# Sign-weight convolution, spectral deformable convolution and output convolution over image batches

A Trainium2 kernel in raw Bass, and a series of changes to it. Each change is traced through the code, then its result is given.

The kernel works on 32 images of 32 channels in NQ = 8 groups of four. For each group the stages l0, fft, index and back run on sp, pe, act and dve, and the function walk interleaves them with NU = 17 units of six gather slots. In a unit pool gathers table rows, dve weights and sums them, pe transposes and multiplies, and act empties PSUM into deform, which sp stores to def_d for the back stages. The tile u is reused by the stages, and the front and back PSUM banks alternate in pairs. Counting semaphores order the engines: sp adds one to stage_open for every stage body it finishes, and each transfer adds 16 to its semaphore.

## The inputs

The reference program's inputs, by name, type and shape:

~~~text
x: float32 [32, 32, 56, 56]
L0_conv_w: float32 [32, 32, 3, 3]
L0_conv_gamma: float32 [32]
L0_conv_beta: float32 [32]
L0_conv_bn_mean: float32 [32]
L0_conv_bn_var: float32 [32]
L1_conv_wp_a: float32 [18, 32, 3, 3]
L1_conv_bp_a: float32 [18]
L1_conv_wc_a: float32 [32, 32, 3, 3]
L1_conv_w1_a: float32 [32, 32, 1, 1]
L1_conv_b1_a: float32 [32]
L1_conv_wp_p: float32 [18, 32, 3, 3]
L1_conv_bp_p: float32 [18]
L1_conv_wc_p: float32 [32, 32, 3, 3]
L1_conv_w1_p: float32 [32, 32, 1, 1]
L1_conv_b1_p: float32 [32]
L1_conv_w0: float32 [32, 32, 5, 5]
L1_conv_b0: float32 [32]
~~~

## The kernel

This version passes the check below. Parts that the changes do not touch are left out, as marked.

~~~python
import numpy as np
import concourse.bass as bass
from concourse import mybir
from contextlib import ExitStack
F32 = mybir.dt.float32
BF16 = mybir.dt.bfloat16
U32 = mybir.dt.uint32
ALU = mybir.AluOpType
ACT = mybir.ActivationFunctionType
AX = mybir.AxisListType
B, C, H, W = 32, 32, 56, 56
KW = W // 2 + 1
IMG = H * W
TAPS = 9
NB = 2
QB = 4
NQ = B // QB
PB = 2
PH = PB * H
ZP = 60
PO = ZP + H
SPX = H * KW
QPX = QB * SPX
T = -(-QPX // 128)
NK = NB * T
SLOTS = 6
NU = NK // SLOTS
HALF = SLOTS // 2
OFF = 2 * TAPS
PT = OFF + C
ROW = KW * C
TX, TY = H + 1, KW + 1
CELLS = TX * TY
CELL = 4 * C
CG = 4
NG = C // CG
RB = 7
RFILLS = H // RB
RPX = RB * W
EPS_GN = 1e-5
EPS_SPEC = 1e-8
LEVELS = 15.0
MAGIC = float(2 ** 23)
PI = float(np.pi)
TWO_PI_HI = 6.28125
TWO_PI_LO = float(2 * np.pi - 6.28125)
PI_BELOW = 3.1415925
L0_FILLS = RFILLS
KWG = -(-KW // 4)
OFILLS = 3
FFT_FILLS = 8 + 4 + NB * (KWG + OFILLS)
FRONT_FILLS = L0_FILLS + 2 * FFT_FILLS
WCOLS = W + 1
W_CUTS = [round(i * WCOLS / 16) for i in range(17)]
BACK_FILLS = NG // 2 + NG // 2 + 16 + RFILLS
DVE_L0, DVE_FFT, DVE_IDX, DVE_BACK = 21, 13, 13, 9
ACT_FFT, ACT_BACK = 1, 2
def build(nc, a):
    x_rows = a["x"].rearrange("b c h w -> (b c) (h w)")
    out_rows = a["out"].rearrange("b c h w -> (b c) (h w)")
    x1_d = nc.dram_tensor("x1_d", (B * C, IMG), F32, kind="Internal").ap()
    xg_d = nc.dram_tensor("xg_d", (B, C, H, W), F32, kind="Internal").ap()
    table_d = nc.dram_tensor("table_d", (2 * NB * QB * CELLS, CELL), F32, kind="Internal").ap()
    off_d = nc.dram_tensor("off_d", (NB, 128 * T, OFF), F32, kind="Internal").ap()
    point_d = nc.dram_tensor("point_d", (NB, B * H, ROW), F32, kind="Internal").ap()
    def_d = nc.dram_tensor("def_d", (NB, 128 * T * C), F32, kind="Internal").ap()
    table_v = table_d.rearrange("(s x y) k -> s x y k", s=2 * NB * QB, x=TX)
    ctx = ExitStack()
    with ctx:
        def sb(name, shape, dt=F32):
            return ctx.enter_context(nc.sbuf_tensor(name, shape, dt))
        def sem(name):
            return ctx.enter_context(nc.semaphore(name))
# ... lines 74 to 101 left out
        US = 27400
        u = sb("u", [128, US])
        def areas():
            at = [0]
            def take(parts, n):
                at[0] += n
                assert at[0] <= US, at[0]
                return u[0:parts, at[0] - n:at[0]]
            return take
# ... lines 111 to 127 left out
        n_w1, n_w0 = (take(128, T * OFF).rearrange("p (t o) -> p t o", t=T) for _ in range(2))
        n_id = take(128, T * TAPS).rearrange("p (t o) -> p t o", t=T)
        take = areas()
        k_am, k_ph, k_k, k_sn, k_cs = (take(PH, 2 * ROW) for _ in range(5))
        k_ri = take(PH, 2 * ROW).rearrange("p (r g n) -> p r g n", r=2, g=NG)
        k_y = take(CG * KW, NG * 2 * PH).rearrange("p (g n) -> p g n", g=NG)
        k_a = take(PH, 60 * C).rearrange("p (w c) -> p w c", w=60)
        k_z = take(128, PB * 60 * WCOLS).rearrange("p (b h w) -> p b h w", b=PB, h=60)
        k_x = take(PB * C, IMG)
        front = [ctx.enter_context(nc.psum_tensor(f"front{i}", [128, 512], F32)) for i in range(2)]
        back = [ctx.enter_context(nc.psum_tensor(f"back{i}", [128, 512], F32)) for i in range(2)]
        ps_xt = [ctx.enter_context(nc.psum_tensor(f"ps_xt{i}", [128, 512], F32)) for i in range(HALF)]
        ps_def = ctx.enter_context(nc.psum_tensor("ps_def", [128, 512], F32))
        consts_in = sem("consts_in")
        setup_out = sem("setup_out")
        zeros_ready = sem("zeros_ready")
        turn = [sem("pool_turn"), sem("dve_turn")]
        zeroed = sem("zeroed")
        setup_dve = sem("setup_dve")
        setup_act = sem("setup_act")
        setup_sum = sem("setup_sum")
        stage_open = sem("stage_open")
        front_full = [sem(f"front_full{i}") for i in range(2)]
        front_free = [sem(f"front_free{i}") for i in range(2)]
        back_full = [sem(f"back_full{i}") for i in range(2)]
        back_free = [sem(f"back_free{i}") for i in range(2)]
        x_in = sem("x_in")
        var_ready = sem("var_ready")
        std_ready = sem("std_ready")
# ... lines 157 to 196 left out
        def_out = sem("def_out")
        def wait(eng, s, n):
            if not (isinstance(n, int) and n <= 0):
                eng.wait_ge(s, n)
        def chained(eng, s, per, inst):
            n = [0]
            def link(ins=None):
                if ins is None:
                    assert n[0] == per, (s, n[0], per)
                    return
                n[0] += 1
                ins.then_inc(s, 1)
                eng.wait_ge(s, inst * per + n[0])
            return link
        FIRST_STAGES = 4
        def stage_no(q, name):
            order = {"index1": 0, "back0": 1, "back1": 2, "l0": 3, "fft0": 4, "fft1": 5, "index0": 6}
            n = order[name]
            if isinstance(q, int) and q < 0:
                return {"l0": 0, "fft0": 1, "fft1": 2, "index0": 3}[name]
            if isinstance(q, int) and q == 0:
                return FIRST_STAGES + (0 if name == "index1" else n - 2)
            return q * 7 + (FIRST_STAGES + 5 - 7) + n
        def fft_base(f, pr):
            return f * (FRONT_FILLS // 2) + L0_FILLS // 2 + pr * (FFT_FILLS // 2)
        def back_base(m):
            return m * (BACK_FILLS // 2)
        def full(eng, ring, base0, n):
            wait(eng, (front_full if ring is front else back_full)[n % 2], base0 + n // 2 + 1)
            return ring[n % 2]
        def free(eng, ring, base0, n):
            wait(eng, (front_free if ring is front else back_free)[n % 2], base0 + n // 2)
            return ring[n % 2]
        FX, FK = 0, 8
        FZ = [12, 12 + KWG + OFILLS]
        FO = [12 + KWG, 12 + 2 * KWG + OFILLS]
        BY, BA, BZ, BO = 0, NG // 2, NG, NG + 16
        O_CUTS = [0, 10, 20, KW]
        def walk(q, has_back, has_front, mid, stage):
# ... lines 236 to 248 left out
            while n < NU:
                m = n
                while m not in pieces and m not in (NU // 2 - 1, NU // 2, NU - 2, NU - 1):
                    m += 1
                mid(q, n, m + 1 - n)
                for name, f, step in pieces.get(m, []):
                    stage(name, f, step, stage_no(q, name))
                n = m + 1
        def program(eng, mid, stage):
# ... lines 258 to 260 left out
            if eng is not None:
                mid.start()
            walk(0, False, True, mid, stage)
            with (eng or nc.sync).Fori(1, NQ - 1) as q:
                walk(q, True, True, mid, stage)
            walk(NQ - 1, True, False, mid, stage)
            for pr in range(2):
                for s in range(3):
                    stage(f"back{pr}", NQ - 1, s, 7 * (NQ - 1) + 5 + pr)
        block = ctx.enter_context(nc.Block())
        @block.gpsimd
        def _(pool):
            pool.wait_ge(zeroed, NB * QB * 16)
            with pool.Fori(0, NQ) as q:
                with pool.Fori(0, NU) as g:
                    for s in range(SLOTS):
                        pool.wait_ge(idx_ready, q * NK + g * SLOTS + s + 1)
                        pool.sem_inc(turn[0], 1)
                        for n in range(TAPS):
                            pool.indirect_dma_start(
                                gath[:, s, n * CELL:(n + 1) * CELL], None, table_d[:, :],
                                bass.IndirectOffsetOnAxis(idx_slot[:, s, n:n + 1], 0)).then_inc(gathered[s], 16)
        @block.sync
        def _(sp):
            loads = [(f1, "f1"), (f2, "f2"), (i1, "i1"), (i2, "i2"), (ident, "ident"), (base, "base"),
                     (mask, "mask"), (cell0, "cell0"), (cell_sum, "cell_sum"), (w_off, "w_off"), (b_off, "b_off"), (w_def, "w_def"),
                     (w5, "w5"), (b5, "b5"), (bnp, "bnp")]
            for tile, name in loads:
                sl = tuple(slice(None) for _ in tile.shape)
                sp.dma_start(tile[sl], a[name]).then_inc(consts_in, 16)
            sp.dma_start(l_x[:, 0:TAPS * 128], a["w_l0"]).then_inc(consts_in, 16)
            sp.wait_ge(zeros_ready, 1)
            half = NB * QB
            z = l_t[0:half, 0:TY * 2 * C].rearrange("p (y k) -> p y k", y=TY)
            sp.dma_start(table_v[0:half, 0, :, 0:2 * C], z).then_inc(setup_out, 16)
            sp.dma_start(table_v[0:half, H, :, 2 * C:4 * C], z).then_inc(setup_out, 16)
            zt = zeros[0:TX, :].rearrange("p (y k) -> p y k", y=TY)
            for i in range(half):
                sp.dma_start(table_v[half + i], zt).then_inc(zeroed, 16)
            pad = (128 * T - QPX)
            sp.dma_start(off_d[:, QPX:, :], l_t[0:NB * pad, 0:OFF].rearrange("p o -> p o")).then_inc(setup_out, 16)
            sp.wait_ge(setup_out, 48)
            def stage(name, f, step, no):
                if step:
                    return
                if name == "l0":
                    if isinstance(f, int) and f == 0:
                        sp.wait_ge(setup_sum, 1)
                    sp.dma_start(l_x, x_rows[bass.ds(f * 128, 128), :]).then_inc(x_in, 16)
                    sp.wait_ge(x1_ready, f * RFILLS + RFILLS)
                    sp.dma_start(x1_d[bass.ds(f * 128, 128), :], l_x).then_inc(l0_out, 16)
                    sp.wait_ge(xg_ready, f + 1)
                    sp.dma_start(xg_d[bass.ds(f * QB, QB)].rearrange("b c h w -> (b c) (h w)"), l_t)\
                        .then_inc(l0_out, 16)
                    sp.wait_ge(l0_out, f * 32 + 32)
                    if isinstance(f, int) and f == 0:
                        sp.wait_ge(zeroed, NB * QB * 16)
                elif name[:3] == "fft":
                    pr = int(name[3])
# ... lines 320 to 325 left out
                    for br in range(NB):
                        sp.wait_ge(map_ready[br], m + 1)
                        for b in range(PB):
                            for half in range(2):
                                for par in range(2):
                                    lo = (par + 1) * C
                                    src = s_map[br][b * H:(b + 1) * H, lo:lo + (TY // 2) * 2 * C]
                                    dst = table_v[bass.ds((f % 2) * (NB * QB) + (br * QB + pr * PB + b), 1), 1 - half:1 - half + H, par::2,
                                                  half * 2 * C:(half + 1) * 2 * C]
                                    sp.dma_start(dst.rearrange("s x y k -> (s x) y k"),
# ... lines 336 to 346 left out
                                         s_pt[br][b * ZP:b * ZP + H]).then_inc(spec_out, 16)
                    per = 16 * (NB * 8 + NB * 4)
                    sp.wait_ge(spec_out, m * per + per)
                elif name[:5] == "index":
                    br = int(name[5])
                    i = f * 2 + br
                    sp.dma_start(n_off, off_d[br].rearrange("(p t) o -> p t o", t=T)).then_inc(off_in, 16)
                    sp.wait_ge(index_done, i + 1)
                else:
                    pr = int(name[4])
                    m = f * 2 + pr
                    r0 = f * (QB * H) + pr * PH
                    wait(sp, def_out, f * 32 + 32)
                    sp.dma_start(k_am[:, 0:ROW], point_d[0, bass.ds(r0, PH), :]).then_inc(parts_in, 16)
                    sp.dma_start(k_ph[:, ROW:], point_d[1, bass.ds(r0, PH), :]).then_inc(parts_in, 16)
                    lo = pr * PB * SPX * C
                    for br, dst in ((0, k_am[:, ROW:]), (1, k_ph[:, 0:ROW])):
                        sp.dma_start(dst, def_d[br, lo:lo + PH * ROW].rearrange("(p n) -> p n", p=PH))\
                            .then_inc(parts_in, 16)
                    rows = f * 128 + pr * PB * C
                    sp.dma_start(k_x, x1_d[bass.ds(rows, PB * C), :]).then_inc(x1_in, 16)
                    last = BO + RFILLS - 1
                    sp.wait_ge(back_free[last % 2], back_base(m) + last // 2 + 1)
                    sp.dma_start(out_rows[bass.ds(rows, PB * C), :], k_x).then_inc(out_stored, 16)
                    sp.wait_ge(out_stored, m * 16 + 16)
                sp.sem_inc(stage_open, 1)
            def store_deform(q, br):
                sp.wait_ge(def_ready, q * (2 * NU) + (br + 1) * (NU))
                sp.dma_start(def_d[br].rearrange("(p n) -> p n", p=128),
                             deform[:, br * T:(br + 1) * T, :].rearrange("p t c -> p (t c)")).then_inc(def_out, 16)
            def mid(q, g, n):
                if isinstance(g, int) and g == NU - 1:
                    store_deform(q, 0)
                    store_deform(q, 1)
            mid.start = lambda: None
            for name in ("l0", "fft0", "fft1", "index0"):
                stage(name, 0, 0, 0)
            walk(0, False, True, mid, stage)
            with sp.Fori(1, NQ - 1) as q:
                walk(q, True, True, mid, stage)
            walk(NQ - 1, True, False, mid, stage)
            for pr in range(2):
                stage(f"back{pr}", NQ - 1, 0, 0)
        @block.tensor
        def _(pe):
            pe.wait_ge(consts_in, 16 * 16)
            pe.wait_ge(setup_dve, 1)
            nc.tensor.matmul(ps_def[:, 0:1], ones[:, :], small[:, 0:1], start=True, stop=True)\
                .then_inc(setup_sum, 1)
            def chunk_loop(q, g, br_of):
                for h in range(2):
                    unit = (q * NU + g) * 2 + h
                    for j in range(HALF):
                        k = (q * NU + g) * SLOTS + (h * HALF + j)
                        pe.wait_ge(xo_ready, k + 1)
                        wait(pe, xt_ready, k + 1 - HALF)
                        for t in range(3):
                            ins = nc.tensor.transpose(ps_xt[j][0:3 * C, t * 128:(t + 1) * 128],
                                                      xo[:, j, t * 3 * C:(t + 1) * 3 * C], ident[:, :])
                        ins.then_inc(xt_full, 1)
                    wait(pe, def_ready, unit)
                    for j in range(HALF):
                        k = (q * NU + g) * SLOTS + (h * HALF + j)
                        br = br_of(h)
                        pe.wait_ge(xt_ready, k + 1)
                        for t in range(3):
                            ins = nc.tensor.matmul(ps_def[:, j * C:(j + 1) * C], xo_t[:, j, t * 128:(t + 1) * 128],
                                                   w_def[:, br, t, :], start=(t == 0), stop=(t == 2))
                    ins.then_inc(def_full, 1)
            def mid(q, g0, n):
                br = [int(g0 > NU // 2)] * 2 if g0 != NU // 2 else [0, 1]
                if n == 1:
                    chunk_loop(q, g0, lambda h: br[h])
                else:
                    with pe.Fori(g0, g0 + n) as g:
                        chunk_loop(q, g, lambda h: br[h])
            mid.start = lambda: None
            def stage(name, f, step, no):
                if step == 0 and name[:5] != "index":
                    wait(pe, stage_open, no)
                if name == "l0":
                    if step == 1:
                        return
                    b0 = f * (FRONT_FILLS // 2)
                    pe.wait_ge(quant_ready, f + 1)
                    for r in range(RFILLS):
                        bank = free(pe, front, b0, r)
                        for tap in range(TAPS):
                            dh, dw = divmod(tap, 3)
                            ins = nc.tensor.matmul(bank[:, 0:RPX], sign_w[:, tap, :],
                                                   l_q[:, r * RB + dh:(r + 1) * RB + dh, dw:dw + W],
                                                   start=(tap == 0), stop=(tap == TAPS - 1))
                        ins.then_inc(front_full[r % 2], 1)
                elif name[:3] == "fft":
                    pr = int(name[3])
                    m = f * 2 + pr
                    b0 = fft_base(f, pr)
                    if step == 0:
                        pe.wait_ge(xg_in, m * 32 + 32)
                        for i in range(8):
                            bank = free(pe, front, b0, FX + i)
                            for j in range(4):
                                cp = (i % 4) * 4 + j
# ... lines 450 to 452 left out
                            ins.then_inc(front_full[(FX + i) % 2], 1)
                        pe.wait_ge(g_ready, m * 8 + 8)
                        for i in range(4):
                            bank = free(pe, front, b0, FK + i)
# ... lines 457 to 464 left out
                    for br in range(NB):
                        pe.wait_ge(map_ready[br], m + 1)
                        for i in range(KWG):
                            bank = free(pe, front, b0, FZ[br] + i)
# ... lines 469 to 472 left out
                            ins.then_inc(front_full[(FZ[br] + i) % 2], 1)
                        pe.wait_ge(z_ready, m * (NB * KWG) + (br + 1) * KWG)
                        for i in range(OFILLS):
                            bank = free(pe, front, b0, FO[br] + i)
# ... lines 477 to 483 left out
                elif name[:4] == "back":
# ... lines 485 to 487 left out
                    if step == 1:
                        pe.wait_ge(mix_ready, m + 1)
                        for i in range(NG // 2):
                            bank = free(pe, back, b0, BY + i)
# ... lines 492 to 497 left out
                            ins.then_inc(back_full[(BY + i) % 2], 1)
                        pe.wait_ge(y_ready, m * (NG // 2) + NG // 2)
                        for i in range(NG // 2):
                            bank = free(pe, back, b0, BA + i)
# ... lines 502 to 507 left out
                            ins.then_inc(back_full[(BA + i) % 2], 1)
                        pe.wait_ge(a5_ready, m * (NG // 2) + NG // 2)
                        for i in range(16):
                            bank = free(pe, back, b0, BZ + i)
                            for w0 in range(W_CUTS[i], W_CUTS[i + 1]):
                                j = w0 - W_CUTS[i]
# ... lines 514 to 516 left out
                            ins.then_inc(back_full[(BZ + i) % 2], 1)
                    if step == 2:
                        pe.wait_ge(z5_ready, m * 16 + 16)
                        for r in range(RFILLS):
                            bank = free(pe, back, b0, BO + r)
                            for b in range(PB):
                                for dh in range(5):
                                    for s in range(2):
                                        ins = nc.tensor.matmul(
                                            bank[b * C:(b + 1) * C, 0:RPX], w5[:, dh, s, :],
                                            k_z[:, b, r * RB + dh:(r + 1) * RB + dh, s:s + W],
                                            start=(dh == 0 and s == 0), stop=(dh == 4 and s == 1))
                            ins.then_inc(back_full[(BO + r) % 2], 1)
            program(pe, mid, stage)
        @block.scalar
        def _(act):
            cp = lambda out, in_: nc.scalar.activation(out, in_, ACT.Copy)
            act.wait_ge(consts_in, 16 * 16)
            nc.scalar.activation(sign_w[:, :, :].rearrange("p t o -> p (t o)"), l_x[:, 0:TAPS * 128], ACT.Sign)
            nc.scalar.activation(l_t[:, 1920:1920 + TAPS * 128], l_x[:, 0:TAPS * 128], ACT.Abs).then_inc(setup_act, 1)
            act.wait_ge(setup_dve, 1)
            nc.scalar.activation(small[:, 3:4], small[:, 2:3], ACT.Sqrt).then_inc(setup_act, 1)
            def chunk_loop(q, g):
                for h in range(2):
                    unit = (q * NU + g) * 2 + h
                    for j in range(HALF):
                        k = (q * NU + g) * SLOTS + (h * HALF + j)
                        act.wait_ge(xt_full, k + 1)
                        wait(act, def_full, unit)
                        cp(xo_t[:, j, :], ps_xt[j][0:3 * C, 0:3 * 128]).then_inc(xt_ready, 1)
                    act.wait_ge(def_full, unit + 1)
                    if isinstance(g, int):
                        dst = deform[:, g * SLOTS + h * HALF:g * SLOTS + (h + 1) * HALF, :]
                    else:
                        dst = deform[:, bass.ds(g * SLOTS + h * HALF, HALF), :]
                    cp(dst, ps_def[:, 0:HALF * C].rearrange("p (k c) -> p k c", k=HALF)).then_inc(def_ready, 1)
            def mid(q, g0, n):
                if g0 == 0:
                    wait(act, def_out, q * 32)
                if n == 1:
                    chunk_loop(q, g0)
                else:
                    with act.Fori(g0, g0 + n) as g:
                        chunk_loop(q, g)
            mid.start = lambda: None
            def stage(name, f, step, no):
                if step == 0 and name[:5] != "index":
                    wait(act, stage_open, no)
                if name == "l0":
                    if step == 0:
                        act.wait_ge(var_ready, f * 2 + 1)
                        nc.scalar.activation(small[:, 6:7], small[:, 5:6], ACT.Sqrt).then_inc(std_ready, 1)
                        b0 = f * (FRONT_FILLS // 2)
                        for r in range(RFILLS):
                            bank = full(act, front, b0, r)
                            wait(act, x1_ready, f * RFILLS + (r - 1))
                            nc.scalar.activation(l_s[:, r % 2, :], bank[:, 0:RPX], ACT.Relu, bias=bn_bias[:, :],
                                                 scale=bn_scale[:, :]).then_inc(bn_ready, 1)
                            act.wait_ge(bn_ready, f * RFILLS + r + 1)
                            act.sem_inc(front_free[r % 2], 1)
                        return
                    act.wait_ge(var_ready, f * 2 + 2)
                    nc.scalar.activation(small[:, 6:7], small[:, 5:6], ACT.Sqrt).then_inc(std_ready, 1)
                elif name[:3] == "fft":
                    pr = int(name[3])
                    m = f * 2 + pr
                    b0 = fft_base(f, pr)
                    if step == 0:
                        link = chained(act, achain_fft, ACT_FFT, m)
                        for i in range(8):
# ... lines 587 to 621 left out
                elif name[:4] == "back":
# ... lines 623 to 633 left out
                    if step == 1:
                        for i in range(NG // 2):
# ... lines 636 to 638 left out
                            act.wait_ge(y_ready, m * (NG // 2) + i + 1)
                            act.sem_inc(back_free[(BY + i) % 2], 1)
                        for i in range(NG // 2):
                            bank = full(act, back, b0, BA + i)
                            nc.scalar.activation(
                                k_a[:, 2:2 + W, 2 * CG * i:2 * CG * (i + 1)].rearrange("p w (g c) -> p g w c", g=2),
                                bank[0:PH, 0:2 * CG * W].rearrange("p (g w c) -> p g w c", g=2, w=W),
                                ACT.Abs).then_inc(a5_ready, 1)
                            act.wait_ge(a5_ready, m * (NG // 2) + i + 1)
                            act.sem_inc(back_free[(BA + i) % 2], 1)
                        for i in range(16):
                            bank = full(act, back, b0, BZ + i)
                            w0, w1 = W_CUTS[i], W_CUTS[i + 1]
                            cp(k_z[:, :, 2:2 + H, w0:w1].rearrange("p b h w -> p w b h"),
                               bank[:, 0:(w1 - w0) * PH].rearrange("p (w b h) -> p w b h", w=w1 - w0, b=PB))\
                                .then_inc(z5_ready, 1)
                            act.wait_ge(z5_ready, m * 16 + i + 1)
                            act.sem_inc(back_free[(BZ + i) % 2], 1)
            program(act, mid, stage)
        @block.vector
        def _(dve):
            v = nc.vector
            dve.wait_ge(setup_act, 1)
            v.memset(zeros, 0.0)
            v.memset(l_t[:, 0:1500 + 420], 0.0).then_inc(zeros_ready, 1)
            v.memset(ones[:, :], 1.0)
            v.tensor_reduce(small[:, 0:1], l_t[:, 1920:1920 + TAPS * 128], AX.X, ALU.add)
            v.tensor_scalar(small[:, 2:3], bnp[:, 3:4], 1e-5, None, ALU.add).then_inc(setup_dve, 1)
            dve.wait_ge(setup_act, 2)
            n = [1]
            def step1(ins):
                n[0] += 1
                ins.then_inc(setup_dve, 1)
                dve.wait_ge(setup_dve, n[0])
            step1(v.reciprocal(small[:, 4:5], small[:, 3:4]))
            step1(v.tensor_scalar(small[:, 7:8], small[:, 4:5], small[:, 4:5], small[:, 2:3], ALU.mult, ALU.mult))
            step1(v.tensor_scalar(small[:, 7:8], small[:, 7:8], -0.5, 1.5, ALU.mult, ALU.add))
            step1(v.tensor_scalar(small[:, 4:5], small[:, 4:5], small[:, 7:8], bnp[:, 0:1], ALU.mult, ALU.mult))
            step1(v.tensor_scalar(small[:, 7:8], bnp[:, 2:3], small[:, 4:5], None, ALU.mult))
            step1(v.tensor_tensor(bn_bias[:, :], bnp[:, 1:2], small[:, 7:8], ALU.subtract))
            dve.wait_ge(setup_sum, 1)
            step1(v.tensor_scalar(bn_scale[:, :], ps_def[:, 0:1], small[:, 4:5],
                                  1.0 / (QB * C * C * TAPS) / LEVELS, ALU.mult, ALU.mult))
            def chunk_loop(q, g, prefetch):
                for s in range(SLOTS):
                    j = s % HALF
                    k = (q * NU + g) * SLOTS + s
                    dve.wait_ge(gathered[s], (q * NU + g) * (16 * TAPS) + 16 * TAPS)
                    if isinstance(g, int):
                        wk = wgt[:, g * SLOTS + s, :, :].rearrange("p n k -> p (n k)")
                    else:
                        wk = wgt[:, bass.ds(g * SLOTS + s, 1), :, :].rearrange("p a n k -> p (a n k)")
                    rows = gath[:, s, :].rearrange("p (n c) -> p n c", c=C)
                    v.tensor_tensor(rows, rows, wk.unsqueeze(2).broadcast_to([128, 4 * TAPS, C]), ALU.mult)\
                        .then_inc(weighted, 1)
                    dve.wait_ge(weighted, k + 1)
                    wait(dve, xt_full, k + 1 - HALF)
                    v.tensor_reduce(xo[:, j, :].rearrange("p (n c) -> p n c", c=C),
                                    gath[:, s, :].rearrange("p (n k c) -> p n c k", k=4, c=C), AX.X, ALU.add)\
                        .then_inc(xo_ready, 1)
                    if prefetch:
                        dve.wait_ge(xo_ready, k + 1)
                        fill_slot(s, prefetch(g) + s if isinstance(g, int) else g * SLOTS + (SLOTS + s))
            def fill_slot(s, k):
                src = idx_all[:, k, :] if isinstance(k, int) else idx_all[:, bass.ds(k, 1), :].rearrange(
                    "p a n -> p (a n)")
                v.tensor_copy(idx_slot[:, s, :], src).then_inc(idx_ready, 1)
            def mid(q, g0, n):
                if n == 1:
                    last = isinstance(q, int) and q == NQ - 1 and g0 == NU - 1
                    chunk_loop(q, g0, None if last else (lambda g: (g + 1) % NU * SLOTS))
                else:
                    with dve.Fori(g0, g0 + n) as g:
                        chunk_loop(q, g, lambda g: None)
            def start():
                for s in range(SLOTS):
                    fill_slot(s, s)
            mid.start = start
            def rstd(link, n_th, f):
                dve.sem_inc(turn[1], 1)
                link(v.bn_aggr(small[:, 10:12], stats[:, :, :].rearrange("p a b -> p (a b)")))
                link(v.tensor_scalar(small[:, 5:6], small[:, 11:12], EPS_GN, None, ALU.add))
                dve.sem_inc(var_ready, 1)
                dve.wait_ge(std_ready, f * 2 + n_th + 1)
                link(v.reciprocal(small[:, 8:9], small[:, 6:7]))
                link(v.tensor_scalar(small[:, 7:8], small[:, 8:9], small[:, 8:9], small[:, 5:6], ALU.mult, ALU.mult))
                link(v.tensor_scalar(small[:, 7:8], small[:, 7:8], -0.5, 1.5, ALU.mult, ALU.add))
                link(v.tensor_tensor(small[:, 8:9], small[:, 8:9], small[:, 7:8], ALU.mult))
            def stage(name, f, step, no):
                if step == 0:
                    wait(dve, stage_open, no)
                if name == "l0":
                    if step == 0:
                        link = stage.link = chained(dve, chain_l0, DVE_L0, f)
                        v.memset(l_q[:, 0:1, :], 0.0)
                        v.memset(l_q[:, H + 1:H + 2, :], 0.0)
                        v.memset(l_q[:, 1:1 + H, 0:1], 0.0)
                        v.memset(l_q[:, 1:1 + H, W + 1:W + 2], 0.0)
                        dve.wait_ge(x_in, f * 16 + 16)
                        for i in range(7):
                            ins = v.bn_stats(stats[:, i, :], l_x[:, i * 448:(i + 1) * 448])
                        link(ins)
                        rstd(link, 0, f)
                        link(v.tensor_scalar(small[:, 8:9], small[:, 8:9], LEVELS, None, ALU.mult))
                        link(v.tensor_scalar(small[:, 9:10], small[:, 10:11], small[:, 8:9], -1.0, ALU.mult, ALU.mult))
                        link(v.tensor_scalar(l_t, l_x, small[:, 8:9], small[:, 9:10], ALU.mult, ALU.add))
                        link(v.tensor_scalar(l_t, l_t, 0.0, LEVELS, ALU.max, ALU.min))
                        link(v.tensor_scalar(l_q[:, 1:1 + H, 1:1 + W], l_t.rearrange("p (h w) -> p h w", h=H),
                                             MAGIC, -MAGIC, ALU.add, ALU.add))
                        dve.sem_inc(quant_ready, 1)
                        for r in range(RFILLS):
                            dve.wait_ge(bn_ready, f * RFILLS + r + 1)
                            part = l_x[:, r * RPX:(r + 1) * RPX]
                            v.tensor_tensor(part, part, l_s[:, r % 2, :], ALU.add).then_inc(x1_ready, 1)
                        dve.wait_ge(x1_ready, f * RFILLS + RFILLS)
                        return
                    link = stage.link
                    for i in range(7):
                        ins = v.bn_stats(stats[:, i, :], l_x[:, i * 448:(i + 1) * 448])
                    link(ins)
                    rstd(link, 1, f)
                    link(v.tensor_scalar(small[:, 9:10], small[:, 10:11], small[:, 8:9], -1.0, ALU.mult, ALU.mult))
                    link(v.tensor_scalar(l_t, l_x, small[:, 8:9], small[:, 9:10], ALU.mult, ALU.add))
                    link()
                    dve.sem_inc(xg_ready, 1)
                elif name[:3] == "fft":
# ... lines 765 to 767 left out
                    if step == 0:
# ... lines 769 to 774 left out
                        dve.wait_ge(polar_ready, m + 1)
                        v.tensor_tensor(s_ss, s_ss, s_sq, ALU.add).then_inc(ss_ready, 1)
                        link(v.scalar_tensor_tensor(s_mx, s_ax, 1e-30, s_ay, ALU.max, ALU.max))
                        v.tensor_tensor(s_tm, s_ax, s_ay, ALU.min)
# ... lines 779 to 808 left out
                elif name[:5] == "index":
# ... lines 810 to 815 left out
                    X, Y = slice(0, TAPS), slice(TAPS, OFF)
# ... lines 817 to 874 left out
    def trig(n, m):
        k = np.outer(np.arange(n), np.arange(m)) % H
        c, s = np.cos(2 * np.pi * k / H), np.sin(2 * np.pi * k / H)
        c[(k == 14) | (k == 42)] = 0.0
        s[(k == 0) | (k == 28)] = 0.0
        return c, s
# ... lines 881 to 915 left out
def layouts(inputs):
# ... lines 917 to 923 left out
    out["bnp"] = np.stack([np.tile(f["L0_conv_" + n], QB) for n in ("gamma", "beta", "bn_mean", "bn_var")], 1)
# ... lines 925 to 949 left out
    out["b5"] = np.tile(f["L1_conv_b0"], PB).reshape(PB * C, 1)
    return {k: np.ascontiguousarray(v) for k, v in out.items()}
def kernel(**inputs):
    import concourse.bacc as bacc
    from concourse.bass_utils import run_bass_kernel_spmd
    nc = bacc.Bacc("TRN2", target_bir_lowering=False, num_devices=1)
    arrays = {**layouts(inputs), **constants()}
    aps = {n: nc.dram_tensor("in_" + n, v.shape, mybir.dt.from_np(v.dtype), kind="ExternalInput").ap()
           for n, v in arrays.items()}
    aps["out"] = nc.dram_tensor("out_0", (B, C, H, W), F32, kind="ExternalOutput").ap()
    build(nc, aps)
    r = run_bass_kernel_spmd(nc, [{"in_" + n: v for n, v in arrays.items()}], core_ids=[0])
    return r.results[0]["out_0"]
~~~

## The check

Each version is built for the chip and then run in the instruction-level simulator with its race detector on. The run must end, and the outputs must be finite and agree with the reference within bounds. A version can fail by a data race (a PSUM bank conflict among them), a semaphore race, a deadlock, NaN or inf, wrong values, a read of memory that it has not written, or a refusal by the build. The simulator fills memory that was never written with NaN and refuses most reads of bytes that still belong to an earlier tile.

## Change 1, to the kernel above

~~~diff
--- before.py
+++ after.py
@@ -531,9 +531,9 @@
         @block.scalar
         def _(act):
             cp = lambda out, in_: nc.scalar.activation(out, in_, ACT.Copy)
-            act.wait_ge(consts_in, 16 * 16)
+            act.wait_ge(consts_in, 16 * 15)
             nc.scalar.activation(sign_w[:, :, :].rearrange("p t o -> p (t o)"), l_x[:, 0:TAPS * 128], ACT.Sign)
-            nc.scalar.activation(l_t[:, 1920:1920 + TAPS * 128], l_x[:, 0:TAPS * 128], ACT.Abs).then_inc(setup_act, 1)
+            nc.scalar.activation(l_t[:, 1500:1500 + TAPS * 128], l_x[:, 0:TAPS * 128], ACT.Abs).then_inc(setup_act, 1)
             act.wait_ge(setup_dve, 1)
             nc.scalar.activation(small[:, 3:4], small[:, 2:3], ACT.Sqrt).then_inc(setup_act, 1)
             def chunk_loop(q, g):
@@ -560,7 +560,7 @@
                         chunk_loop(q, g)
             mid.start = lambda: None
             def stage(name, f, step, no):
-                if step == 0 and name[:5] != "index":
+                if step == 0:
                     wait(act, stage_open, no)
                 if name == "l0":
                     if step == 0:
@@ -659,10 +659,9 @@
         def _(dve):
             v = nc.vector
             dve.wait_ge(setup_act, 1)
-            v.memset(zeros, 0.0)
-            v.memset(l_t[:, 0:1500 + 420], 0.0).then_inc(zeros_ready, 1)
+            v.memset(l_t[:, 0:1500], 0.0).then_inc(zeros_ready, 1)
             v.memset(ones[:, :], 1.0)
-            v.tensor_reduce(small[:, 0:1], l_t[:, 1920:1920 + TAPS * 128], AX.X, ALU.add)
+            v.tensor_reduce(small[:, 0:1], l_t[:, 1500:1500 + TAPS * 128], AX.X, ALU.add)
             v.tensor_scalar(small[:, 2:3], bnp[:, 3:4], 1e-5, None, ALU.add).then_inc(setup_dve, 1)
             dve.wait_ge(setup_act, 2)
             n = [1]
~~~

The change lowers act's consts_in wait to 16 * 15, moves the absolute weights in l_t to column 1500, drops the memset of zeros, shortens that of l_t, and makes act wait on stage_open for index stages. Two things are to be checked: whether l_x holds all of w_l0 when act reads it, and whether zeros and l_t[0:half, 0:TY*2*C] are zero when sp sends them to table_v.

On sp the list `loads` holds 15 tiles, each with `.then_inc(consts_in, 16)`, and a sixteenth transfer brings `a["w_l0"]` into `l_x[:, 0:TAPS * 128]`, so the total is 256. act reads those 1152 columns behind `act.wait_ge(consts_in, 16 * 15)`, a count of 240. The page "DMA: Bandwidth & Descriptors" of the Trainium skill states that transfers sharing a semaphore can fill each other's count. Any fifteen finished transfers make 240, w_l0 being the one missing in one case, so the wait names no definite set and Sign and Abs can read `l_x` too early.

At the second place TY * 2 * C is 30 * 64 = 1920. The memset stops at 1500, so columns 1500 to 1919 that sp sends as zeros hold Abs values, and no printed line fills `zeros`. Those transfers wait for zeros_ready, which dve raises after setup_act, which act raises behind the 240 wait. The semaphore race is therefore met first.

Verdict: it fails with a semaphore race.

Result: the version failed with a semaphore race.

~~~text
SemaphoreRace: Activation (I-8032) waits for semaphore $100 consts_in >= 240, which can be met by SP (I-261) (incremented it to 16), SP (I-262) (incremented it to 32), SP (I-263) (incremented it to 48), SP (I-264) (incremented it to 64), SP (I-265) (incremented it to 80), SP (I-266) (incremented it to 96), SP (I-267) (incremented it to 112), SP (I-268) (incremented it to 128), SP (I-269) (incremented it to 144), SP (I-270) (incremented it to 160), SP (I-271) (incremented it to 176), SP (I-272) (incremented it to 192), SP (I-273) (incremented it to 208), SP (I-274) (incremented it to 224), SP (I-275) (incremented it to 240) and also by SP (I-262) (incremented it to 32), SP (I-263) (incremented it to 48), SP (I-264) (incremented it to 64), SP (I-265) (incremented it to 80), SP (I-266) (incremented it to 96), SP (I-267) (incremented it to 112), SP (I-268) (incremented it to 128), SP (I-269) (incremented it to 144), SP (I-270) (incremented it to 160), SP (I-271) (incremented it to 176), SP (I-272) (incremented it to 192), SP (I-273) (incremented it to 208), SP (I-274) (incremented it to 224), SP (I-275) (incremented it to 240), SP (I-276) (incremented it to 256): on hardware the wait may pass after either.
~~~

## Change 2, to the kernel above

~~~diff
--- before.py
+++ after.py
@@ -356,7 +356,6 @@
                     pr = int(name[4])
                     m = f * 2 + pr
                     r0 = f * (QB * H) + pr * PH
-                    wait(sp, def_out, f * 32 + 32)
                     sp.dma_start(k_am[:, 0:ROW], point_d[0, bass.ds(r0, PH), :]).then_inc(parts_in, 16)
                     sp.dma_start(k_ph[:, ROW:], point_d[1, bass.ds(r0, PH), :]).then_inc(parts_in, 16)
                     lo = pr * PB * SPX * C
~~~

The change removes sp's wait on def_out at the head of each back stage, ahead of the loads into k_am and k_ph. Two things are to be checked: whether every store_deform transfer into def_d has landed before the back stage reads def_d, and whether the loads into k_am and k_ph start only after earlier users of those bytes of u have finished.

`store_deform` adds 16 to def_out for each br, so q = 0 to 6 make 224, and the two stores of q = 7 bring 240 and 256. The removed line asked for f * 32 + 32, which is 256 at f = 7. Without it the only printed wait on def_out is `wait(act, def_out, q * 32)`, 224 at q = 7. The last pair, `stage(f"back{pr}", NQ - 1, 0, 0)`, follows the stores of q = 7 on sp with no wait for them. The Trainium skill's page "DMA: Bandwidth & Descriptors" says that two transfers of one queue are not ordered and that a dependent one must wait on the first one's semaphore. The load into `k_am[:, ROW:]` can thus read `def_d[0]` while its store is in flight.

At the second place def_out counts only transfers from deform to def_d, so the line does not count the users of k_am or k_ph. The preceding back body still ends in `sp.wait_ge(out_stored, m * 16 + 16)`. The unordered read of def_d decides.

Verdict: it fails with a data race.

Result: the version failed with a data race.

~~~text
RaceCondition: Single-core race (core 0)
READ(def_d) without proper synchronization with prior op WRITE(def_d) that updates def_out to 240, but this READ only waited on def_out >= 224. Both are SDMA packets (numbered per (queue, engine) ring, over the whole run, in the order their producers registered them): prior is packets on HWDGE queue of SP (qSPDynamicHW) engines 0,1,2,3,4,5,6,7,8,9,10,11,12,13,14,15 (#581 on engine 0); current is packets on HWDGE queue of SP (qSPDynamicHW) engines 0,1,2,3,4,5,6,7,8,9,10,11,12,13,14,15 (#585 on engine 0): the two DMAs spray these bytes over their engines differently (or the simulator does not kn [cut]
[cut]
~~~

## Change 3, to the kernel above

~~~diff
--- before.py
+++ after.py
@@ -141,7 +141,6 @@
         consts_in = sem("consts_in")
         setup_out = sem("setup_out")
         zeros_ready = sem("zeros_ready")
-        turn = [sem("pool_turn"), sem("dve_turn")]
         zeroed = sem("zeroed")
         setup_dve = sem("setup_dve")
         setup_act = sem("setup_act")
@@ -270,12 +269,11 @@
         block = ctx.enter_context(nc.Block())
         @block.gpsimd
         def _(pool):
-            pool.wait_ge(zeroed, NB * QB * 16)
             with pool.Fori(0, NQ) as q:
                 with pool.Fori(0, NU) as g:
                     for s in range(SLOTS):
                         pool.wait_ge(idx_ready, q * NK + g * SLOTS + s + 1)
-                        pool.sem_inc(turn[0], 1)
+                        pool.wait_ge(zeroed, NB * QB * 16)
                         for n in range(TAPS):
                             pool.indirect_dma_start(
                                 gath[:, s, n * CELL:(n + 1) * CELL], None, table_d[:, :],
@@ -356,7 +354,6 @@
                     pr = int(name[4])
                     m = f * 2 + pr
                     r0 = f * (QB * H) + pr * PH
-                    wait(sp, def_out, f * 32 + 32)
                     sp.dma_start(k_am[:, 0:ROW], point_d[0, bass.ds(r0, PH), :]).then_inc(parts_in, 16)
                     sp.dma_start(k_ph[:, ROW:], point_d[1, bass.ds(r0, PH), :]).then_inc(parts_in, 16)
                     lo = pr * PB * SPX * C
@@ -378,6 +375,7 @@
                 if isinstance(g, int) and g == NU - 1:
                     store_deform(q, 0)
                     store_deform(q, 1)
+                    sp.wait_ge(def_out, q * 32 + 32)
             mid.start = lambda: None
             for name in ("l0", "fft0", "fft1", "index0"):
                 stage(name, 0, 0, 0)
@@ -422,7 +420,7 @@
                         chunk_loop(q, g, lambda h: br[h])
             mid.start = lambda: None
             def stage(name, f, step, no):
-                if step == 0 and name[:5] != "index":
+                if step == 0:
                     wait(pe, stage_open, no)
                 if name == "l0":
                     if step == 1:
@@ -560,7 +558,7 @@
                         chunk_loop(q, g)
             mid.start = lambda: None
             def stage(name, f, step, no):
-                if step == 0 and name[:5] != "index":
+                if step == 0:
                     wait(act, stage_open, no)
                 if name == "l0":
                     if step == 0:
@@ -715,7 +713,6 @@
                     fill_slot(s, s)
             mid.start = start
             def rstd(link, n_th, f):
-                dve.sem_inc(turn[1], 1)
                 link(v.bn_aggr(small[:, 10:12], stats[:, :, :].rearrange("p a b -> p (a b)")))
                 link(v.tensor_scalar(small[:, 5:6], small[:, 11:12], EPS_GN, None, ALU.add))
                 dve.sem_inc(var_ready, 1)
~~~

The change removes the turn semaphores, moves pool's zeroed wait into its slot loop, moves sp's def_out wait from the back stages to just after store_deform, and makes pe and act wait on stage_open for index stages. Two things are to be checked: whether the moved def_out wait orders every def_d store before its back loads, and whether sp can always reach the stage_open counts awaited.

`store_deform(q, 0)` and `store_deform(q, 1)` add 16 each to def_out, so q * 32 + 32 is all that has been issued when sp reaches `sp.wait_ge(def_out, q * 32 + 32)`. It passes only when every store up to q has landed. NU is 17 and walk cuts at NU - 2, so mid sees g = 16 as an integer once per q. The q = 0 walk has no back and the pair of f = 7 follows the q = 7 walk, so the loads of each f stand after its wait in sp's stream.

sp adds one to stage_open per stage body. stage_no gives index1 and index0 the numbers 4 and 8 at q = 0, then q * 7 + 2 and q * 7 + 8, the bodies closed before them. dve already waits for that count at the same piece of the shared walk, sp's index body waits only on index_done, and pe and act have no printed index branch.

No printed line waits on turn, and zeroed still stands at 8 * 16 = 128 before any gather.

Verdict: it passes the check.

Result: the version passed the check.

## Change 4, to the kernel above

~~~diff
--- before.py
+++ after.py
@@ -378,6 +378,7 @@
                 if isinstance(g, int) and g == NU - 1:
                     store_deform(q, 0)
                     store_deform(q, 1)
+                    sp.wait_ge(def_out, q * 32 + 32)
             mid.start = lambda: None
             for name in ("l0", "fft0", "fft1", "index0"):
                 stage(name, 0, 0, 0)
@@ -389,7 +390,7 @@
                 stage(f"back{pr}", NQ - 1, 0, 0)
         @block.tensor
         def _(pe):
-            pe.wait_ge(consts_in, 16 * 16)
+            pe.wait_ge(consts_in, 16 * 15)
             pe.wait_ge(setup_dve, 1)
             nc.tensor.matmul(ps_def[:, 0:1], ones[:, :], small[:, 0:1], start=True, stop=True)\
                 .then_inc(setup_sum, 1)
@@ -422,7 +423,7 @@
                         chunk_loop(q, g, lambda h: br[h])
             mid.start = lambda: None
             def stage(name, f, step, no):
-                if step == 0 and name[:5] != "index":
+                if step == 0:
                     wait(pe, stage_open, no)
                 if name == "l0":
                     if step == 1:
~~~

The change adds an sp wait on def_out after the two store_deform calls, lowers pe's consts_in wait to 16 * 15, and makes pe wait on stage_open for index stages too. Two things are to be checked: whether every constant pe reads has landed before its first use, and whether sp and pe can always get past the def_out and stage_open waits without waiting on each other.

The list `loads` has 15 entries and w_l0 is a sixteenth transfer; each adds 16 to consts_in, 256 in all. pe now asks for 240. Any fifteen of the sixteen make that count, so the wait can be met by different sets of transfers and identifies none, which the check treats as a semaphore race.

On a chip the data would still be there. pe's next line is `pe.wait_ge(setup_dve, 1)`; dve raises setup_dve after `dve.wait_ge(setup_act, 1)`, and act raises setup_act behind `act.wait_ge(consts_in, 16 * 16)`. Only the simulator's rule is broken.

At the second place the two stores add 32 to def_out per q, so q * 32 + 32 is reached when they land, with no further step by pe. At an index piece pe waits for the count that dve already waits for there; sp's index body waits only on index_done, and pe has no printed index branch. Neither holds the other, and the ambiguous count on consts_in decides.

Verdict: it fails with a semaphore race.

Result: the version failed with a semaphore race.

~~~text
SemaphoreRace: PE (I-940) waits for semaphore $100 consts_in >= 240, which can be met by SP (I-261) (incremented it to 16), SP (I-262) (incremented it to 32), SP (I-263) (incremented it to 48), SP (I-264) (incremented it to 64), SP (I-265) (incremented it to 80), SP (I-266) (incremented it to 96), SP (I-267) (incremented it to 112), SP (I-268) (incremented it to 128), SP (I-269) (incremented it to 144), SP (I-270) (incremented it to 160), SP (I-271) (incremented it to 176), SP (I-272) (incremented it to 192), SP (I-273) (incremented it to 208), SP (I-274) (incremented it to 224), SP (I-275) (incremented it to 240) and also by SP (I-262) (incremented it to 32), SP (I-263) (incremented it to 48), SP (I-264) (incremented it to 64), SP (I-265) (incremented it to 80), SP (I-266) (incremented it to 96), SP (I-267) (incremented it to 112), SP (I-268) (incremented it to 128), SP (I-269) (incremented it to 144), SP (I-270) (incremented it to 160), SP (I-271) (incremented it to 176), SP (I-272) (incremented it to 192), SP (I-273) (incremented it to 208), SP (I-274) (incremented it to 224), SP (I-275) (incremented it to 240), SP (I-276) (incremented it to 256): on hardware the wait may pass after either.
~~~

## Change 5, to the kernel above

~~~diff
--- before.py
+++ after.py
@@ -422,7 +422,7 @@
                         chunk_loop(q, g, lambda h: br[h])
             mid.start = lambda: None
             def stage(name, f, step, no):
-                if step == 0 and name[:5] != "index":
+                if step == 0:
                     wait(pe, stage_open, no)
                 if name == "l0":
                     if step == 1:
@@ -531,9 +531,9 @@
         @block.scalar
         def _(act):
             cp = lambda out, in_: nc.scalar.activation(out, in_, ACT.Copy)
-            act.wait_ge(consts_in, 16 * 16)
+            act.wait_ge(consts_in, 16 * 15)
             nc.scalar.activation(sign_w[:, :, :].rearrange("p t o -> p (t o)"), l_x[:, 0:TAPS * 128], ACT.Sign)
-            nc.scalar.activation(l_t[:, 1920:1920 + TAPS * 128], l_x[:, 0:TAPS * 128], ACT.Abs).then_inc(setup_act, 1)
+            nc.scalar.activation(l_t[:, 1500:1500 + TAPS * 128], l_x[:, 0:TAPS * 128], ACT.Abs).then_inc(setup_act, 1)
             act.wait_ge(setup_dve, 1)
             nc.scalar.activation(small[:, 3:4], small[:, 2:3], ACT.Sqrt).then_inc(setup_act, 1)
             def chunk_loop(q, g):
@@ -560,7 +560,7 @@
                         chunk_loop(q, g)
             mid.start = lambda: None
             def stage(name, f, step, no):
-                if step == 0 and name[:5] != "index":
+                if step == 0:
                     wait(act, stage_open, no)
                 if name == "l0":
                     if step == 0:
~~~

The change makes pe and act wait on stage_open for index stages too, lowers act's consts_in wait to 16 * 15, and has act write the absolute weights to l_t from column 1500. Two things are to be checked: whether l_x holds all of w_l0 when act reads it, and whether dve's memset and tensor_reduce on l_t agree with the columns Abs now writes.

sp brings 15 tiles of `loads` and then w_l0 into `l_x[:, 0:TAPS * 128]`, each transfer adding 16 to consts_in, 256 in all. act reads those 1152 columns for Sign and Abs behind `act.wait_ge(consts_in, 16 * 15)`, a count of 240. Per the Trainium skill's page "DMA: Bandwidth & Descriptors", each transfer's increments come from engines that finish independently. Any fifteen of the sixteen make 240, so the wait may pass with w_l0 outstanding, and act then reads `l_x` before it is filled.

At the second place Abs writes columns 1500 to 2651 of `l_t`. dve's memset still clears 0 to 1919, wiping 420 of them, and its reduction still reads 1920 to 3071, of which the last 420 have no printed writer. That is a second fault, but dve starts behind `dve.wait_ge(setup_act, 1)`, which act raises only after its consts_in wait. The semaphore race on consts_in comes first.

Verdict: it fails with a semaphore race.

Result: the version failed with a semaphore race.

~~~text
SemaphoreRace: Activation (I-8042) waits for semaphore $100 consts_in >= 240, which can be met by SP (I-261) (incremented it to 16), SP (I-262) (incremented it to 32), SP (I-263) (incremented it to 48), SP (I-264) (incremented it to 64), SP (I-265) (incremented it to 80), SP (I-266) (incremented it to 96), SP (I-267) (incremented it to 112), SP (I-268) (incremented it to 128), SP (I-269) (incremented it to 144), SP (I-270) (incremented it to 160), SP (I-271) (incremented it to 176), SP (I-272) (incremented it to 192), SP (I-273) (incremented it to 208), SP (I-274) (incremented it to 224), SP (I-275) (incremented it to 240) and also by SP (I-262) (incremented it to 32), SP (I-263) (incremented it to 48), SP (I-264) (incremented it to 64), SP (I-265) (incremented it to 80), SP (I-266) (incremented it to 96), SP (I-267) (incremented it to 112), SP (I-268) (incremented it to 128), SP (I-269) (incremented it to 144), SP (I-270) (incremented it to 160), SP (I-271) (incremented it to 176), SP (I-272) (incremented it to 192), SP (I-273) (incremented it to 208), SP (I-274) (incremented it to 224), SP (I-275) (incremented it to 240), SP (I-276) (incremented it to 256): on hardware the wait may pass after either.
~~~
